# A change to a kernel

A Trainium2 kernel in raw Bass. Each change is traced through the code before it is run; then its result is given, and at the end why.

## The inputs

From the reference program:

~~~python
kernel_name = 'mk_flamingo_gated_d2_seqx_r8_46c3a9'
~~~

The reference program's inputs, by name, type and shape:

~~~text
x: float32 [16, 128, 256]
ctx_2048: float32 [16, 128, 256]
mask_Bx1x2048_fk1: float32 [16, 1, 256]
g_xattn: float32 [2]
g_ffn: float32 [2]
L0_xattn_Wq: float32 [128, 128]
L0_xattn_bq: float32 [128]
L0_xattn_Wk: float32 [128, 128]
L0_xattn_bk: float32 [128]
L0_xattn_Wv: float32 [128, 128]
L0_xattn_bv: float32 [128]
L0_ffn_gate_w: float32 [1024, 256]
L0_ffn_gate_b: float32 [1024]
L0_ffn_val_w: float32 [1024, 256]
L0_ffn_val_b: float32 [1024]
L0_ffn_out_w: float32 [256, 1024]
L0_ffn_out_b: float32 [256]
L1_xattn_q_w: float32 [256, 2048]
L1_xattn_q_b: float32 [2048]
L1_xattn_k_w: float32 [256, 2048]
L1_xattn_k_b: float32 [2048]
L1_xattn_v_w: float32 [256, 2048]
L1_xattn_v_b: float32 [2048]
L1_xattn_ki_w: float32 [256, 2048]
L1_xattn_ki_b: float32 [2048]
L1_xattn_vi_w: float32 [256, 2048]
L1_xattn_vi_b: float32 [2048]
L1_xattn_o_w: float32 [2048, 256]
L1_xattn_o_b: float32 [256]
L1_xattn_nq_s: float32 [2048]
L1_xattn_nkt_s: float32 [2048]
L1_xattn_nki_s: float32 [2048]
L1_ffn_positions: int32 [2, 128]
L1_ffn_ln1_w: float32 [256]
L1_ffn_ln2_w: float32 [256]
L1_ffn_q_w: float32 [3072, 256]
L1_ffn_kv_w: float32 [4160, 256]
L1_ffn_o_w: float32 [256, 2048]
L1_ffn_gate_w: float32 [16, 256]
L1_ffn_w1: float32 [16, 352, 256]
L1_ffn_w2: float32 [16, 256, 176]
L1_ffn_sh_gu_w: float32 [704, 256]
L1_ffn_sh_down_w: float32 [256, 352]
~~~

## The kernel

This version passes the check below. Parts that the changes do not touch are left out, as marked.

~~~python
import numpy as np
from contextlib import ExitStack
import concourse.bass as bass
from concourse import mybir
from concourse.bass import ds
F32 = mybir.dt.float32
F32R = mybir.dt.float32r
BF16 = mybir.dt.bfloat16
ALU = mybir.AluOpType
ACT = mybir.ActivationFunctionType
AX = mybir.AxisListType
P = 128
BATCHES, TOKENS, DIM = 16, 128, 256
KT = DIM // P
NEG = 1.0e6
A_HEADS, A_HD = 16, 8
A_SLOTS = 4
A_TILES = A_HEADS // A_SLOTS
A_ROWS = P // A_SLOTS
A_ROOT = float(A_HD) ** 0.5
# ... lines 21 to 33 left out
    def sem(self, name):
        self.sems.append(self.nc.alloc_semaphore(f"{self.tag}_{name}"))
        return self.sems[-1]
def after(eng, sem, value):
    if not (isinstance(value, int) and value <= 0):
        eng.wait_ge(sem, value)
# ... lines 40 to 51 left out
    x = stack.enter_context(nc.sbuf_tensor("x_sb", [P, BATCHES, DIM], F32))
# ... lines 53 to 62 left out
A_LAG = 24
A_BUFS = 4
# ... lines 65 to 72 left out
        self.ld_w = s.sem("ld_wk"), s.sem("ld_wq")
# ... lines 74 to 89 left out
def attend_channels(nc, res, io, gate, work):
    x_sb, ident = res["x"], res["ident"]
    with ExitStack() as stack:
# ... lines 93 to 95 left out
        wraw = s.sb("wraw", [P, 2 * 512 + P])
        wh = s.sb("wh", [P, 2 * 512 + P], F32R)
        wl = s.sb("wl", [P, 2 * 512 + P], F32R)
# ... lines 99 to 103 left out
        ecst = s.sb("ecst", [4 * BATCHES, 2])
# ... lines 105 to 123 left out
        ks = s.sb("ks", [P, A_BUFS, A_TILES, DIM], F32R)
# ... lines 125 to 127 left out
        PR = 8
        prob = s.sb("prob", [P, PR, 2, DIM])
        early = prob[0:4, :, :, :].rearrange("p a t n -> p (a t n)")
        braw, bhi = early[:, 0:1152], early[:, 1152:2304].bitcast(F32R)
# ... lines 132 to 134 left out
        add = s.sb("add", [P, DIM])
        S1_BANKS = 3
        proj = [s.ps(f"proj{k}", [P, 2, DIM]) for k in range(2)]
        s1 = [s.ps(f"s1_{k}", [P, 2, DIM]) for k in range(S1_BANKS)]
        s2 = [s.ps(f"s2_{k}", [P, 2, DIM]) for k in range(2)]
        out = s.ps("out", [P, 2, DIM])
        ld_w, ld_b, ld_e, ld_g = s.sem("ld_w"), s.sem("ld_b"), s.sem("ld_e"), s.sem("ld_g")
        ld_x, ld_c, ld_m = ([s.sem(f"{n}{k}") for k in range(2)] for n in ("ld_x", "ld_c", "ld_m"))
        w_hi, w_lo, b_hi, b_ext = s.sem("w_hi"), s.sem("w_lo"), s.sem("b_hi"), s.sem("b_ext")
# ... lines 144 to 151 left out
        q_hi, k_hi, v_ready = s.sem("q_hi"), s.sem("k_hi"), s.sem("v_ready")
        q_stack, k_stack = s.sem("q_stack"), s.sem("k_stack")
        s1_psum, max_ready = s.sem("s1_psum"), s.sem("max_ready")
        mT_psum, mT_ready = s.sem("mT_psum"), s.sem("mT_ready")
        m_in = [s.sem(f"m_in{p}") for p in range(2)]
        s2_psum, prob_ready = s.sem("s2_psum"), s.sem("prob_ready")
# ... lines 158 to 162 left out
        U = A_HEADS
        ALL = BATCHES * U
        FIRST = 4
        SLOTS = range(-U, ALL + 4 * U)
        def unit1(t):
            return divmod(t, U) if 0 <= t < ALL else None
        def unit2(t):
            return divmod(t - A_LAG, U) if 0 <= t - A_LAG < ALL else None
        def built(t):
            return t // U + 1 if t // U + 1 < BATCHES else None
# ... lines 173 to 180 stand in the diff
            return (b, rest // 8) if rest % 8 == 0 and 0 <= b < BATCHES else None
        def closed(t):
            b = (t - A_LAG - 30) // U
            return b if (t - A_LAG - 30) % U == 0 and 0 <= b < BATCHES else None
        def prepared(t):
# ... lines 186 to 192 stand in the diff
            return (5 * b + ORDER.index(f"{kind}{part}")) % 2
        def freed(eng, b, kind, part):
            k = 5 * b + ORDER.index(f"{kind}{part}") - 2
            if k < 0:
                return
            pb, i = divmod(k, 5)
            if i < 2:
                eng.wait_ge(q_stack, 2 * pb + i + 1)
            elif i < 4:
                eng.wait_ge(k_stack, 2 * pb + i - 1)
            else:
                eng.wait_ge(v_ready, pb + 1)
        def s1_use(b, u):
            return (U + 1) * b + u + (1 if u >= 2 else 0)
        def s1_free(eng, use):
# ... lines 208 to 212 left out
            else:
                eng.wait_ge(max_ready, min(U * b + (i if i < 2 else i - 1) + 1, ALL))
# ... lines 215 to 219 left out
        with nc.Block() as block:
            @block.sync
            def _(sp):
                lo, rest = slice(0, FIRST), slice(FIRST, BATCHES)
                sp.dma_start(x_sb[:, lo, :], io["x"][lo].rearrange("b p n -> p b n")).then_inc(ld_x[0], 16)
                sp.dma_start(wraw[:, 0:512], io["a_wq4"]).then_inc(ld_w, 16)
                sp.dma_start(wraw[:, 512:1024], io["a_wk4"]).then_inc(ld_w, 16)
# ... lines 227 to 238 stand in the diff
                def maxima(b):
                    sp.wait_ge(mT_ready, b + 1)
                    for r in range(A_SLOTS):
                        row = A_ROWS * r + 27
                        sp.dma_start(qs[row:row + 1, b % A_BUFS, :, :].bitcast(F32),
# ... lines 244 to 269 left out
            def _(pool):
# ... lines 271 to 273 left out
                def centre_x(b):
                    pool.wait_ge(ld_m[b >= FIRST], 16)
# ... lines 276 to 278 left out
                def centre_c(b):
                    pool.wait_ge(ld_m[b >= FIRST], 16)
                    pool.wait_ge(ld_c[b >= FIRST], 16)
# ... lines 282 to 310 left out
                pool.tensor_tensor(rstd[:, 0:FIRST], var[:, 0:FIRST], half[:, 0:FIRST], ALU.pow).then_inc(rstd_ready, 1)
# ... lines 312 to 317 left out
                for t in SLOTS:
# ... lines 319 to 325 left out
                    if t == REST_POW:
                        pool.wait_ge(var_ready, 2)
                        pool.tensor_tensor(rstd[:, FIRST:BATCHES], var[:, FIRST:BATCHES], half[:, FIRST:BATCHES], ALU.pow)\
                            .then_inc(rstd_ready, 1)
                    if closed(t) is not None and closed(t) < BATCHES - 1:
                        close(closed(t))
            @block.scalar
# ... lines 333 to 349 stand in the diff
                    act.activation(xn[:, b % 2, :], x_sb[:, b, :], ACT.Identity, scale=rstd[:, b:b + 1],
                                   bias=nbias[:, b:b + 1]).then_inc(xn_ready, 1)
# ... lines 352 to 356 left out
                def round_piece(b, kind, part):
# ... lines 358 to 361 left out
                    else:
                        act.wait_ge(q_stack, 2 * b + part + 1)
                    act.activation(hi[:, part, :, :], proj[bank_of(b, kind, part)][:, :, :], ACT.Copy).then_inc(hi_s, 1)
                def read_v(b):
# ... lines 366 to 368 left out
                    act.activation(vT[:, b % A_BUFS, :, :, 0:A_HD],
                                   proj[bank_of(b, "v", 0)][:, :, 0:P].rearrange("p t (h d) -> p t h d", h=A_HEADS),
                                   ACT.Copy).then_inc(v_ready, 1)
                def read_maxima(b):
# ... lines 373 to 376 left out
                    act.activation(mT[:, b % 2, :], s1[use % S1_BANKS][0:A_HEADS, 0, :], ACT.Copy, scale=-1.0)\
                        .then_inc(mT_ready, 1)
                def gated_mask(b):
                    act.wait_ge(ld_m[b >= FIRST], 16)
                    after(act, x_done, 3 * (b - 2) + 2)
                    act.activation(tgm[:, b % 2, :], tm[:, b, :], ACT.Copy, scale=tg[:, 0:1]).then_inc(tgm_ready, 1)
                def exponential(w):
                    if w % A_SLOTS == 0:
                        after(act, out_psum, w // A_SLOTS + 1 - PR // A_SLOTS)
# ... lines 386 to 392 stand in the diff
                    if half == 0 and b >= 2:
                        act.wait_ge(sent[b % 2], 128 * (b // 2))
                    act.activation(osb[:, b % 2, 2 * half:2 * half + 2, :], out[:, :, :], ACT.Copy)\
# ... lines 396 to 420 left out
            def _(pe):
                def project(b, kind, part, j):
                    psum_s, k = (q_psum, 0) if kind == "q" else (k_psum, 1)
                    h, l = ((xh, xl), (ch, cl))[k]
                    if j == 0:
                        freed(pe, b, kind, part)
                        pe.wait_ge((xl_ready, cl_ready)[k], b + 1)
                        if b == 0 and k == 0 and part == 0:
                            pe.wait_ge(w_lo, 1)
# ... lines 430 to 451 left out
                def first(b, u, t):
                    j, r = divmod(u, A_SLOTS)
                    rows = slice(A_ROWS * r, A_ROWS * r + A_ROWS)
                    use = s1_use(b, u)
                    if t == 0:
                        if u % 8 == 0:
                            pe.wait_ge(q_stack, 2 * b + u // 8 + 1)
                            pe.wait_ge(k_stack, 2 * b + u // 8 + 1)
# ... lines 460 to 464 left out
                def second(b, v, t):
                    j, r = v // A_SLOTS, (v + 2) % A_SLOTS
                    rows = slice(A_ROWS * r, A_ROWS * r + A_ROWS)
                    w = U * b + v
# ... lines 469 to 476 stand in the diff
                def turn_maxima(b):
                    use = (U + 1) * (b + 1) + 2
                    pe.wait_ge(max_ready, U * (b + 1))
                    s1_free(pe, use)
                    for t in range(2):
                        mm = pe.transpose(s1[use % S1_BANKS][0:A_HEADS, 0, P * t:P * t + P], mx[:, b % 2, t, :], ident[:, :])
                    mm.then_inc(mT_psum, 1)
                def weigh(b, j):
                    pe.wait_ge(prob_ready, U * b + A_SLOTS * (j + 1))
                    if j == 0:
                        pe.wait_ge(v_ready, b + 1)
# ... lines 488 to 498 left out
                def turn_over(bank, count):
                    for n in range(count):
                        pe.matmul(bank, ident[:, :], ident[:, :], start=True, stop=True)
                turn_over(out[:, 0, 0:P], WARM)
                for t in SLOTS:
# ... lines 504 to 513 left out
                    u, b = t % U, built(t)
                    if b is not None:
                        if u in (0, 4, 8, 12):
                            project(b, *PIECES[u], 0)
# ... lines 518 to 533 stand in the diff
                    for n in range(a, b):
                        dve.bn_stats(stats[:, n, :], x_sb[:, n, :]).then_inc(ln_own, 1)
                def condense(a, b, base):
# ... lines 537 to 541 left out
                def mean_bias(a, b, k):
                    dve.wait_ge(rstd_ready, k + 1)
                    dve.scalar_tensor_tensor(nbias[:, a:b], mv[:, a:b, 0], -1.0, rstd[:, a:b], ALU.mult, ALU.mult)\
# ... lines 545 to 565 stand in the diff
                    hi_s, stack_s, k = (q_hi, q_stack, 0) if kind == "q" else (k_hi, k_stack, 1)
                    t = (qs, ks)[k]
                    dve.wait_ge(hi_s, 2 * b + part + 1)
                    after(dve, s2_psum, U * (b - A_BUFS + 1))
                    dve.scalar_tensor_tensor(t[:, b % A_BUFS, 2 * part:2 * part + 2, :], hi[:, part, :, :].bitcast(F32),
                                             cst[:, k:k + 1], proj[bank_of(b, kind, part)][:, :, :],
                                             ALU.mult, ALU.add).then_inc(stack_s, 1)
                def take_max(b, u):
                    dve.wait_ge(s1_psum, U * b + u + 1)
# ... lines 575 to 594 left out
                for t in SLOTS:
# ... lines 596 to 600 left out
                    if t < 0 and u % 4 == 2:
                        n = FIRST + 3 * (u // 4)
                        dve.wait_ge(ld_x[1], 16)
# ... lines 604 to 615 left out
def bit_linear_ffn(nc, res, gate_w, val_w, out_w, bias, bias_part, out_b, gate, blank_rows, work):
    x_sb, ident = res["x"], res["ident"]
    HID = 4 * DIM
    HT = HID // P
    HALF = HID // 2
    FIRST = 4
    POOLED = 4
    with ExitStack() as stack:
        s = Scope(nc, stack, "b")
        raw = s.sb("raw", [P, 3, KT * HID])
# ... lines 626 to 628 left out
        braw = s.sb("braw", [3, 2, HID])
# ... lines 630 to 678 left out
        ld_w = [s.sem(f"ld_w{k}") for k in range(3)]
        ld_b, ld_s = s.sem("ld_b"), s.sem("ld_s")
# ... lines 681 to 702 left out
        with nc.Block() as block:
            @block.sync
            def _(sp):
# ... lines 706 to 719 left out
                slots, results, fill, filled = blank_rows
# ... lines 721 to 1105 left out
GB = 4
GROUPS = BATCHES // GB
QUADS = HEADS // 4
GT = GB * TOKENS
UNITS = GROUPS * 4
def prepare_tokens(nc, x_sb, ident, xn, xTh, xTl, eps, weight=None, centre=False, fetch=None, saved=None):
# ... lines 1112 to 1118 left out
        wb = s.sb("wb", [P, DIM])
# ... lines 1120 to 1205 left out
        FIRST = 4
        SPAN = 4 * TOKENS
        raw, rkb = work.turned_context(), work.key_rows()
# ... lines 1209 to 1224 left out
        ld_c, ld_b = loads
# ... lines 1226 to 1377 left out
                def mean_bias(k, a, b):
                    dve.wait_ge(rstd_ready, k + 1)
                    dve.scalar_tensor_tensor(nbias[:, a:b], mv[:, a:b, 0], -1.0, rstd[:, a:b], ALU.mult, ALU.mult)\
                        .then_inc(nbias_ready, 1)
# ... lines 1382 to 1469 left out
def attend_tokens(nc, tag, x_sb, ident, q_parts, kv_parts, first, cols, gate, rowmul, rqs, nrqs, spare=None):
    normed = cols is not None
    QC = 4 * HD
    with ExitStack() as stack:
# ... lines 1474 to 1483 left out
        if spare is None:
            prob = s.sb("prob", [P, 2, GB, TOKENS])
            pT = s.sb("turned", [P, 2, GB, TOKENS])
        else:
            prob, pT = (spare[:, 2 * GT * k:2 * GT * k + 2 * GT].rearrange("p (n b t) -> p n b t", n=2, b=GB)
# ... lines 1489 to 1507 left out
        ld_o, ld_b = s.sem("ld_o"), s.sem("ld_b")
# ... lines 1509 to 1513 left out
        v_psum, v_ready = s.sem("v_psum"), s.sem("v_ready")
        s_psum, s_read, mx_ready, nb_ready = (s.sem(n) for n in ("s_psum", "s_read", "mx_ready", "nb_ready"))
        exp_ready, rsum_ready, prob_ready = (s.sem(n) for n in ("exp_ready", "rsum_ready", "prob_ready"))
# ... lines 1517 to 1533 left out
        with nc.Block() as block:
# ... lines 1535 to 1561 left out
            def _(act):
# ... lines 1563 to 1585 left out
                def copy_k(t, h):
# ... lines 1587 to 1589 left out
                    if normed:
                        ins = act.activation(o, i_, ACT.Identity, bias=bqk[:, 1, h:h + 1])
                    else:
                        ins = act.activation(o, i_, ACT.Copy)
                    ins.then_inc(k_ready, 1)
                def exponentials(t, k):
                    g_, p = k // 4, k % 2
                    act.wait_ge(nb_ready, t + 1)
                    for b in range(GB):
                        r = GB * g_ + b
                        ins = act.activation(prob[:, p, b, :], prob[:, p, b, :], ACT.Exp, bias=nb[:, p, b:b + 1],
                                             scale=rqs[:, r:r + 1], accum_out=sums[:, p, b:b + 1])
# ... lines 1602 to 1606 left out
                def round_oT(t, k):
                    act.wait_ge(oT_psum, t + 1)
                    after(act, acc_psum, t - 1)
                    if normed:
                        ins = act.activation(oT_h[:, k % 2, :, :], oT_ps[:, :, :], ACT.Identity,
                                             bias=bv[:, k % 4:k % 4 + 1])
                    else:
                        ins = act.activation(oT_h[:, k % 2, :, :], oT_ps[:, :, :], ACT.Copy)
# ... lines 1615 to 1757 left out
            def _(dve):
# ... lines 1759 to 1765 left out
                def scale_k(i, h):
# ... lines 1767 to 1769 left out
                    for n in range(2):
                        for kt in range(KT):
                            ins = dve.tensor_tensor(raw_qk[:, 1, kt, c], raw_qk[:, 1, kt, c], knorm[:, n, c], ALU.mult)
# ... lines 1773 to 1777 left out
                def split_qk(i, h):
                    dve.wait_ge(wqk_hi, i * 4 + h + 1)
                    c = slice(HD * h, HD * h + HD)
                    for kt in range(KT):
                        ins = dve.tensor_tensor(wqkv_l[:, 0:2, kt, c], raw_qk[:, :, kt, c],
# ... lines 1783 to 1798 left out
                def copy_q(t, h):
                    dve.wait_ge(qk_psum, 2 * t + 1)
                    after(dve, s_psum, t - 1)
                    if normed:
                        ins = dve.tensor_scalar(qk[:, h % 2, 0, :], qk_ps[0][:, :], bqk[:, 0, h:h + 1], None, ALU.add)
                    else:
                        ins = dve.tensor_copy(qk[:, h % 2, 0, :], qk_ps[0][:, :])
# ... lines 1806 to 1825 left out
                def rest_oT(t, k):
                    dve.wait_ge(oT_hi, t + 1)
                    o, i_, hi = oT_l[:, k % 2, :, :], oT_ps[:, :, :], oT_h[:, k % 2, :, :].bitcast(F32)
                    if normed:
                        ins = dve.scalar_tensor_tensor(o, i_, bv[:, k % 4:k % 4 + 1], hi, ALU.add, ALU.subtract)
                    else:
                        ins = dve.tensor_tensor(o, i_, hi, ALU.subtract)
# ... lines 1833 to 1860 left out
                if normed:
                    dve.wait_ge(ld_b, 32)
# ... lines 1863 to 1875 left out
                dve.wait_ge(x_added, GROUPS * QUADS)
def text_free_attention(nc, res, work, ctx_in, w, cols, key_norm, out_b, gate):
    x_sb, ident = res["x"], res["ident"]
    with ExitStack() as stack:
# ... lines 1880 to 1886 left out
        first = QuadWeights(nc, stack, "cw", w, key_norm)
        with ExitStack() as inner:
# ... lines 1889 to 1893 left out
            loads = ld_c, ld_b = i.sem("ld_c"), i.sem("ld_b")
            def fetch(sp):
                sp.dma_start(ctx_sb[:, :, 0:DIM], ctx_in.rearrange("b p n -> p b n")).then_inc(ld_c, 16)
                sp.dma_start(ob[:, :], out_b.broadcast_to([P, DIM])).then_inc(ld_b, 16)
                sp.dma_start(g[:, :], gate.broadcast_to([P, 1])).then_inc(ld_b, 16)
# ... lines 1899 to 1902 left out
EXPERTS, EXPERT_HID, SHARED_HID, TOPK = 16, 176, 352, 4
QHD = 192
PAIRS_ALL = BATCHES * TOKENS * TOPK
# ... lines 1906 to 1912 stand in the diff
D_COLS = 2 * DIM
EARLY, SHARED, BEFORE = 5, 9, 12
# ... lines 1915 to 1917 left out
TABLE = 80
PLANE = BATCHES * TOKENS
PLANES = 4
Y_BUFS = 4
class ExpertWeights:
    def __init__(self, nc, stack, w, w2):
# ... lines 1924 to 1926 left out
        self.raw = s.sb("raw", [P, RAW_BUFS, W_COLS])
# ... lines 1928 to 1930 left out
        self.rows = s.sb("rows", [P, X_OWN, ROW])
        self.loose = s.sb("loose", [P, X_LOOSE * ROW])
# ... lines 1933 to 1936 left out
        self.ld_e = [s.sem(f"ld_e{k}") for k in range(RAW_BUFS)]
        self.w_hi, self.w_lo = s.sem("w_hi"), s.sem("w_lo")
    def load(self, sp, e):
        sp.dma_start(self.raw[:, e % RAW_BUFS, :], self.w[e]).then_inc(self.ld_e[e % RAW_BUFS], 16)
# ... lines 1941 to 1949 left out
    def fetched(self, eng, t):
        eng.wait_ge(self.x_in[t % X_SEMS], 16 * (t // X_SEMS + 1))
# ... lines 1952 to 1956 left out
    def split_hi(self, act, big, e):
        act.wait_ge(self.ld_e[e % RAW_BUFS], 16 * (e // RAW_BUFS + 1))
        act.activation(big[:, 2 * W_COLS * e:2 * W_COLS * e + W_COLS], self.raw[:, e % RAW_BUFS, :], ACT.Copy)\
           .then_inc(self.w_hi, 1)
    def split_lo(self, dve, big, e):
        c = 2 * W_COLS * e
        dve.wait_ge(self.w_hi, e + 1)
        dve.tensor_tensor(big[:, c + W_COLS:c + 2 * W_COLS], self.raw[:, e % RAW_BUFS, :],
                          big[:, c:c + W_COLS].bitcast(F32), ALU.subtract).then_inc(self.w_lo, 1)
def sort_and_share(nc, x_sb, ident, first, big, ln2, gate_w, gu_w, down_w, consts, gate, slots, filled):
    PAD = EXPERTS + 4
    DEEP = 8
# ... lines 1969 to 1984 left out
    with ExitStack() as stack:
        s = Scope(nc, stack, "e")
        cons = s.sb("cons", [P, P + BATCHES * TOPK])
        steps = s.sb("steps", [P, EXPERTS * EXPERTS + 3 * TABLE + P])
        g = s.sb("g", [P, 1])
        wb = s.sb("wb", [P, DIM])
# ... lines 1991 to 1998 left out
        rows = first.rows
# ... lines 2000 to 2013 left out
        stairs = s.sb("stairs", [P, EXPERTS, EXPERTS])
        ends = s.sb("ends", [P, EXPERTS])
        base = s.sb("base", [P, EXPERTS])
        place = sh
        first4 = s.sb("first4", [P, BATCHES, 8])
        tile_of = s.sb("tile_of", [P, BATCHES, TOPK])
        lane_of = s.sb("lane_of", [P, BATCHES, TOPK])
# ... lines 2021 to 2026 stand in the diff
        silu = first.loose[:, names_end:names_end + 2 * GT].rearrange("p (a t) -> p a t", a=2)
        hid = silu
# ... lines 2029 to 2041 left out
        consts_set, own, shifted, exp_ready = s.sem("consts_set"), s.sem("own"), s.sem("shifted"), s.sem("exp_ready")
        tanh_ready, tri_ready, chosen_ready = s.sem("tanh_ready"), s.sem("tri_ready"), s.sem("chosen_ready")
# ... lines 2044 to 2049 stand in the diff
        table_own = s.sem("table_own")
        FREED = {n: -(-((n + 1 - EARLY) * 2 * W_COLS) // (2 * KT * GT)) for n in range(EARLY, SHARED)}
        SPLIT_HI = {6: 5, 7: 6, 9: 7, 10: 8}
# ... lines 2053 to 2055 left out
        with nc.Block() as block:
            @block.sync
            def _(sp):
                sp.dma_start(wb[:, :], ln2.broadcast_to([P, DIM])).then_inc(ld_n, 16)
                sp.dma_start(raw_g[:, :, :], gate_w).then_inc(ld_g, 16)
                sp.dma_start(cons[:, :], consts[:, 0:P + BATCHES * TOPK]).then_inc(ld_c, 16)
                sp.dma_start(steps[:, :], consts[:, P + BATCHES * TOPK:]).then_inc(ld_c, 16)
                sp.dma_start(g[:, :], gate.broadcast_to([P, 1])).then_inc(ld_t, 16)
                sp.dma_start(raw_gu[:, :], gu_w).then_inc(ld_s, 16)
                sp.dma_start(raw_d[:, :], down_w).then_inc(ld_s, 16)
                for n in range(RAW_BUFS):
                    first.load(sp, n)
# ... lines 2068 to 2074 stand in the diff
                    first.load(sp, n)
            @block.gpsimd
            def _(pool):
# ... lines 2078 to 2181 left out
            def _(act):
# ... lines 2183 to 2186 left out
                    act.activation(silu[r, t % 2, :], g_ps[t % 2][r, :], ACT.Silu).then_inc(silu_ready, 1)
                def round_hid(t):
                    r = slice(0, width(t % SH_TILES))
# ... lines 2190 to 2195 stand in the diff
                    act.wait_ge(turned_psum, m + 1)
                    act.activation(xTh[m // PG][:, :, 2 * P * (m % PG):2 * P * (m % PG) + 2 * P],
                                   turned[m % 4][:, :, :, :].rearrange("p k b t -> p k (b t)"), ACT.Copy).then_inc(x_hi, 1)
                act.wait_ge(ld_s, 32)
                act.activation(gu_hf, raw_gu[:, :], ACT.Copy).then_inc(sh_hi, 1)
                act.activation(d_hf, raw_d[:, :], ACT.Copy).then_inc(sh_hi, 1)
                act.wait_ge(ld_c, 32)
                act.activation(tri[:, :], cons[:, 0:P], ACT.Copy).then_inc(tri_ready, 1)
                act.wait_ge(shifted, 1)
                act.activation(e[:, :, 0:EXPERTS], sh[:, :, :], ACT.Exp).then_inc(exp_ready, 1)
                act.wait_ge(ld_t, 16)
                act.activation(first.tg[:, :], g[:, :], ACT.Tanh).then_inc(tanh_ready, 1)
                for n in range(EARLY):
# ... lines 2209 to 2216 stand in the diff
                round_hid(UNITS_S - 1)
                act.wait_ge(u_psum, UNITS_S)
                for n in range(SHARED, BEFORE):
                    first.split_hi(act, big, n)
# ... lines 2221 to 2224 left out
            def _(dve):
                links = [0]
                def chained(ins):
                    links[0] += 1
                    ins.then_inc(own, 1)
# ... lines 2230 to 2233 left out
                def rest_x(m):
                    dve.wait_ge(x_hi, m + 1)
                    cols = slice(2 * P * (m % PG), 2 * P * (m % PG) + 2 * P)
                    dve.tensor_tensor(xTl[m // PG][:, :, cols], turned[m % 4][:, :, :, :].rearrange("p k b t -> p k (b t)"),
                                      xTh[m // PG][:, :, cols].bitcast(F32), ALU.subtract).then_inc(x_lo, 1)
# ... lines 2239 to 2254 left out
                times = steps[:, squared:squared + TABLE]
# ... lines 2256 to 2298 left out
                dve.tensor_tensor(d_lf, raw_d[:, :], d_hf.bitcast(F32), ALU.subtract).then_inc(sh_lo, 1)
# ... lines 2300 to 2303 left out
                dve.tensor_tensor(sh[:, :, :], logits[:, :, :], mx[:, :].unsqueeze(2).broadcast_to([P, BATCHES, EXPERTS]),
                                  ALU.subtract).then_inc(shifted, 1)
                dve.wait_ge(exp_ready, 1)
                dve.wait_ge(consts_set, 4)
                for b in range(BATCHES):
                    ins = dve.max(top[:, b, :], e[:, b, 0:EXPERTS])
# ... lines 2310 to 2312 left out
                for b in range(BATCHES):
                    ins = dve.match_replace(rep[:, b, :], top[:, b, :], e[:, b, :], -2.0)
# ... lines 2315 to 2339 left out
                for b in range(BATCHES):
                    ins = dve.max(first4[:, b, :], place[:, b, :])
                chained(ins)
                chained(dve.tensor_scalar(tile_of[:, :, :], first4[:, :, 0:TOPK], 1.0 / P, -64.5 / P, ALU.mult, ALU.add))
                chained(dve.tensor_scalar(tile_of[:, :, :], tile_of[:, :, :], ROUND, None, ALU.add))
                chained(dve.tensor_scalar(tile_of[:, :, :], tile_of[:, :, :], ROUND, None, ALU.subtract))
                chained(dve.scalar_tensor_tensor(lane_of[:, :, :], tile_of[:, :, :], -float(P), first4[:, :, 0:TOPK],
                                                 ALU.mult, ALU.add))
                def locate(b):
# ... lines 2349 to 2358 stand in the diff
                                              ALU.mult, ALU.add))
                    chained(dve.tensor_scalar(wanted[:, 0, :], wanted[:, 0, :], 0.0, None, ALU.max))
                    chained(dve.tensor_scalar(wanted[:, 1, :], wanted[:, 0, :], 1.0 / PLANE, -(PLANE / 2 + 0.5) / PLANE,
# ... lines 2362 to 2396 left out
                dve.wait_ge(x_added, GROUPS)
def routed_experts(nc, x_sb, ident, first, big, before, slots, results, out):
    D_BUFS = 8
    with ExitStack() as stack:
# ... lines 2401 to 2406 left out
        hT = s.sb("hTs", [HALF_HID, 2, 2, P])
        ysb = s.sb("ysb", [P, Y_BUFS, DIM])
# ... lines 2409 to 2418 stand in the diff
        y_ps = [s.ps(f"y{k}", [P, 512]) for k in range(2)]
        sent = [s.sem(f"sent{k}") for k in range(Y_BUFS)]
# ... lines 2421 to 2426 left out
        planes_in = [s.sem(f"planes_in{n}_{k}") for n in range(GROUPS) for k in range(PLANES)]
        added, stored = s.sem("added"), s.sem("stored")
# ... lines 2429 to 2432 left out
        def rows_by(t):
            return min(NT, X_AHEAD + (t + 1) * (NT - X_AHEAD) // (NT - X_SEMS - 1))
        def all_sent(eng):
            for k in range(Y_BUFS):
# ... lines 2437 to 2443 stand in the diff
            def _(sp):
                def store(n):
                    b = slice(GB * n, GB * n + GB)
                    sp.wait_ge(added, PLANES * (n + 1))
                    sp.dma_start(out[b].rearrange("b p n -> p b n"), x_sb[:, b, :]).then_inc(stored, 16)
                for g_ in range(GROUPS):
                    after(sp, x_kept, g_)
                    sp.dma_start(x0[:, :, :], before[GB * g_:GB * g_ + GB].rearrange("b p n -> p b n")).then_inc(ld_x0, 16)
# ... lines 2452 to 2463 stand in the diff
                for t in range(X_EARLY, X_AHEAD):
                    first.gather(pool, slots, t, X_SEMS)
                for t in range(NT):
                    pool.wait_ge(y_copied, t + 1)
                    pool.indirect_dma_start(results[:, :], bass.IndirectOffsetOnAxis(first.dest[:, t:t + 1], 0),
# ... lines 2469 to 2474 left out
            def _(act):
# ... lines 2476 to 2479 left out
                def copy_y(t):
                    act.wait_ge(y_psum, t + 1)
                    after(act, sent[t % Y_BUFS], 16 * (t // Y_BUFS))
                    act.activation(ysb[:, t % Y_BUFS, :], y_ps[t % 2][:, 0:DIM], ACT.Copy).then_inc(y_copied, 1)
                def copy_h(t):
                    act.wait_ge(hT_psum, t + 1)
                    after(act, y_psum, t - 1)
                    act.activation(hT[:, t % 2, :, :], hT_ps[t % 2][0:HALF_HID, 0:2, :], ACT.Copy).then_inc(hT_ready, 1)
                def round_x(t):
                    act.wait_ge(xT_psum, t + 1)
                    after(act, gu_psum, t - 1)
                    act.activation(xh[:, t % 2, :, :], xT_ps[t % 2][:, 0:KT, :], ACT.Copy).then_inc(x_hi, 1)
                for i in range(-2, NT + 2):
# ... lines 2493 to 2497 left out
                        copy_h(i - 1)
                    if 0 <= i + 2 < NT:
# ... lines 2500 to 2506 stand in the diff
            def _(pe):
                def turn_x(t):
# ... lines 2509 to 2559 left out
            def _(dve):
# ... lines 2561 to 2573 left out
                def rest_x(t):
                    dve.wait_ge(x_hi, t + 1)
                    dve.tensor_tensor(xl[:, t % 2, :, :], xT_ps[t % 2][:, 0:KT, :], xh[:, t % 2, :, :].bitcast(F32),
                                      ALU.subtract).then_inc(x_lo, 1)
# ... lines 2578 to 2591 left out
                dve.wait_ge(x_kept, GROUPS)
                for n in range(GROUPS):
                    b = slice(GB * n, GB * n + GB)
# ... lines 2595 to 2601 stand in the diff
    scale = float(QHD) ** -0.5
    with ExitStack() as inner:
        s = Scope(nc, inner, "d0")
        xTh = s.sb("xTh", [P, KT, BATCHES * TOKENS], F32R)
        xTl = s.sb("xTl", [P, KT, BATCHES * TOKENS], F32R)
        s1 = Scope(nc, inner, "d1")
# ... lines 2608 to 2610 left out
        saved, blank = s1.sem("saved"), s1.sem("blank")
        with nc.Block() as block:
# ... lines 2613 to 2616 left out
            def _(pool):
                pool.memset(causal[:, :, :], 0.0).then_inc(blank, 1)
                pool.memset(rqs[:, :], scale).then_inc(blank, 1)
                pool.memset(nrqs[:, :], -scale).then_inc(blank, 1)
# ... lines 2621 to 2629 left out
    with ExitStack() as middle:
        m = Scope(nc, middle, "w")
        big = m.sb("all", [P, EXPERTS * 2 * W_COLS], F32R)
        first = ExpertWeights(nc, middle, expert_w, expert_d)
        sort_and_share(nc, x_sb, ident, first, big, ln2, gate_w, gu_w, down_w, consts, gate, slots, filled)
        routed_experts(nc, x_sb, ident, first, big, before, slots, results, out)
def gated_layers(nc, io, out):
    with ExitStack() as stack:
# ... lines 2638 to 2640 left out
        slots = nc.dram_tensor("token_rows", (1 + BATCHES * TOKENS, ROW), F32, kind="Internal").ap()
        results = nc.dram_tensor("slot_results", (PLANES * PLANE + Y_BUFS * P, DIM), F32, kind="Internal").ap()
# ... lines 2643 to 2652 left out
def lay_out(inputs):
# ... lines 2654 to 2668 left out
    rows = np.zeros((4, 2, A_TILES * A_SLOTS, A_ROWS), np.float32)
# ... lines 2670 to 2713 left out
    out["d_expert_d"] = w2.transpose(0, 2, 1).reshape(EXPERTS, 2, HALF_HID, DIM).transpose(2, 0, 1, 3)\
        .reshape(HALF_HID, EXPERTS * D_COLS)
    out["d_gu_w"] = sh.reshape(2, SHARED_HID, KT, P).transpose(3, 0, 2, 1).reshape(P, -1)
    down = np.zeros((SH_TILES * SH_ROWS, DIM), sd.dtype)
    down[:SHARED_HID] = sd.T
# ... lines 2719 to 2725 stand in the diff
                            np.arange(TABLE, dtype=np.float32), lane + 1])
    out["d_consts"] = np.concatenate([below, label, np.tile(steps, (P, 1)),
                                      -1 - spill, spill], 1).astype(np.float32)
    out["d_fill"] = np.zeros((Y_BUFS * P, ROW), np.float32)
    return {n: np.ascontiguousarray(v) for n, v in out.items()}
def kernel(**inputs):
# ... lines 2732 to 2735 left out
    io = {n: nc.dram_tensor(f"in_{n}", a.shape, mybir.dt.from_np(a.dtype), kind="ExternalInput").ap()
# ... lines 2737 to 2741 left out
~~~

## The check

Each version is built for the chip and then run in the instruction-level simulator with its race detector on. The run must end, and the outputs must be finite and agree with the reference within bounds. A version can fail by a data race, a semaphore race, a deadlock, NaN or inf, wrong values, a read of memory that it has not written, or a refusal by the build. The simulator fills memory that was never written with NaN and refuses most reads of bytes that still belong to an earlier tile.

## Change 1, to the kernel above

~~~diff
--- before.py
+++ after.py
@@ -173,8 +173,15 @@
         def turned(t):
             b = t // U - 1
             return b if t % U == 1 and 0 <= b < BATCHES else None
+        LAST = ALL + 2 - A_LAG
+        late = s2 + s1
+        def s2_bank(w):
+            return s2[w % 2] if w < LAST else late[(w - LAST + LAST % 2) % len(late)]
+        SLOW = LAST // A_SLOTS * A_SLOTS
         def weighed(t):
             w = t - A_LAG - 2
+            if w >= SLOW:
+                w -= 2
             return (w // U, w % U // A_SLOTS) if 0 <= w < ALL and w % A_SLOTS == A_SLOTS - 1 else None
         def copied(t):
             b, rest = divmod(t - A_LAG - 10, U)
@@ -186,7 +193,7 @@
             b = t // U + 2
             return b if 2 <= b < BATCHES else None
         PIECES = {0: ("q", 0), 4: ("q", 1), 8: ("k", 0), 12: ("k", 1), 14: ("v", 0)}
-        WARM = 48
+        WARM = 40
         REST_POW, REST_BIAS = 12, 20
         ORDER = ("q0", "q1", "k0", "k1", "v0")
         def bank_of(b, kind, part):
@@ -227,12 +234,12 @@
                 sp.dma_start(wraw[:, 1024:1152], io["a_wv"]).then_inc(ld_w, 16)
                 sp.dma_start(cst[:, :], io["a_consts"]).then_inc(ld_w, 16)
                 sp.dma_start(g[:, :], gate.broadcast_to([P, 1])).then_inc(ld_g, 16)
-                sp.dma_start(x_sb[:, rest, :], io["x"][rest].rearrange("b p n -> p b n")).then_inc(ld_x[1], 16)
                 sp.wait_ge(m_parts, 1)
                 sp.wait_ge(blank_ext, 2)
                 for k in range(4):
                     sp.dma_start(mext[k:k + 1, :].rearrange("o (b n) -> o b n", n=DIM).bitcast(F32),
                                  mparts[BATCHES * k:BATCHES * k + BATCHES, :].bitcast(F32)).then_inc(m_ext, 16)
+                sp.dma_start(x_sb[:, rest, :], io["x"][rest].rearrange("b p n -> p b n")).then_inc(ld_x[1], 16)
                 sp.dma_start(ctx_sb[:, rest, :], io["ctx"][rest].rearrange("b p n -> p b n")).then_inc(ld_c[1], 16)
                 sp.dma_start(tm[:, rest, :].rearrange("p b n -> p (b n)"),
                              io["mask"][:, FIRST * DIM:].broadcast_to([P, (BATCHES - FIRST) * DIM])).then_inc(ld_m[1], 16)
@@ -333,17 +340,17 @@
             def _(act):
                 lo = slice(0, FIRST)
                 act.dma_start(mraw[:, :], io["mask4"]).then_inc(ld_e, 16)
-                act.dma_start(ecst[:, :], io["a_econsts"]).then_inc(ld_b, 16)
+                act.dma_start(ecst[:, :], io["a_econsts"]).then_inc(ld_e, 16)
+                act.dma_start(braw[:, :], io["a_bias"]).then_inc(ld_b, 16)
                 act.dma_start(tm[:, lo, :].rearrange("p b n -> p (b n)"),
                               io["mask"][:, 0:FIRST * DIM].broadcast_to([P, FIRST * DIM])).then_inc(ld_m[0], 16)
                 act.dma_start(ctx_sb[:, lo, :], io["ctx"][lo].rearrange("b p n -> p b n")).then_inc(ld_c[0], 16)
-                act.dma_start(braw[:, :], io["a_bias"]).then_inc(ld_b, 16)
-                act.wait_ge(ld_e, 16)
+                act.wait_ge(ld_e, 32)
                 act.activation(mhi[:, :], mraw[:, :], ACT.Copy).then_inc(m_hi, 1)
-                act.wait_ge(ld_b, 32)
-                act.activation(bhi[:, :], braw[:, :], ACT.Copy).then_inc(b_hi, 1)
                 act.wait_ge(ld_w, 16 * 4)
                 act.activation(wh[:, :], wraw[:, :], ACT.Copy).then_inc(w_hi, 1)
+                act.wait_ge(ld_b, 16)
+                act.activation(bhi[:, :], braw[:, :], ACT.Copy).then_inc(b_hi, 1)
                 def normal_x(b):
                     act.wait_ge(nbias_ready, 2 if b >= FIRST else 1)
                     after(act, xm_ready, b - 1)
@@ -386,7 +393,7 @@
                     if w == 0:
                         act.wait_ge(b_ext, 1)
                     act.wait_ge(s2_psum, w + 1)
-                    act.activation(prob[:, w % PR, :, :], s2[w % 2][:, :, :], ACT.Exp, scale=1.0 / A_ROOT)\
+                    act.activation(prob[:, w % PR, :, :], s2_bank(w)[:, :, :], ACT.Exp, scale=1.0 / A_ROOT)\
                         .then_inc(prob_ready, 1)
                 def copy_out(b, half):
                     act.wait_ge(out_psum, A_TILES * b + 2 * half + 2)
@@ -469,8 +476,13 @@
                     if t == 0:
                         if v == 0:
                             pe.wait_ge(m_in[b % 2], 64 * (b // 2 + 1))
-                        after(pe, prob_ready, w - 1)
-                    mm = pe.matmul(s2[w % 2][:, t, :], ks[rows, b % A_BUFS, j, P * t:P * t + P],
+                        if w < LAST + 2:
+                            after(pe, prob_ready, w - 1)
+                        elif w < LAST + len(late):
+                            pe.wait_ge(mT_ready, BATCHES)
+                        else:
+                            pe.wait_ge(prob_ready, w - len(late) + 1)
+                    mm = pe.matmul(s2_bank(w)[:, t, :], ks[rows, b % A_BUFS, j, P * t:P * t + P],
                                    qs[rows, b % A_BUFS, j, :], start=True, stop=True)
                     if t == 1:
                         mm.then_inc(s2_psum, 1)
@@ -518,16 +530,6 @@
                             project(b, *PIECES[u], 1)
                         if u == 14:
                             project_v(b)
-                    if t < 0 and u % 4:
-                        turn_over(out[:, 0, 0:P], 1)
-                    if 0 <= t < A_LAG:
-                        turn_over(out[:, 0, 0:P], 1 + (t + 1) % 2)
-                    if t == ALL:
-                        pe.wait_ge(q_stack, 2 * BATCHES)
-                        pe.wait_ge(k_stack, 2 * BATCHES)
-                        pe.wait_ge(v_ready, BATCHES)
-                    if ALL <= t < ALL + A_LAG and t % 2 == 0:
-                        turn_over(proj[0][:, 0, 0:P], 1)
             @block.vector
             def _(dve):
                 def measure(a, b):
@@ -545,21 +547,21 @@
                         .then_inc(nbias_ready, 1)
                 dve.memset(vT[:, :, :, :, :], 0.0).then_inc(vT_blank, 1)
                 dve.wait_ge(m_hi, 1)
-                dve.wait_ge(ld_e, 16)
-                dve.wait_ge(ld_b, 32)
+                dve.wait_ge(ld_e, 32)
                 dve.scalar_tensor_tensor(mparts[:, :], mhi[:, :].bitcast(F32), ecst[:, 1:2], mraw[:, :],
                                          ALU.mult, ALU.add).then_inc(m_parts, 1)
                 dve.wait_ge(ld_x[0], 16)
                 measure(0, FIRST)
                 condense(0, FIRST, 0)
+                dve.wait_ge(w_hi, 1)
+                dve.wait_ge(ld_w, 16 * 4)
+                dve.tensor_tensor(wl[:, :], wraw[:, :], wh[:, :].bitcast(F32), ALU.subtract).then_inc(w_lo, 1)
+                mean_bias(0, FIRST, 0)
                 dve.wait_ge(b_hi, 1)
+                dve.wait_ge(ld_b, 16)
                 dve.wait_ge(blank_ext, 2)
                 dve.scalar_tensor_tensor(bext[0:4, :], bhi[:, :].bitcast(F32), ecst[0:4, 0:1], braw[:, :],
                                          ALU.mult, ALU.add).then_inc(b_ext, 1)
-                mean_bias(0, FIRST, 0)
-                dve.wait_ge(w_hi, 1)
-                dve.wait_ge(ld_w, 16 * 4)
-                dve.tensor_tensor(wl[:, :], wraw[:, :], wh[:, :].bitcast(F32), ALU.subtract).then_inc(w_lo, 1)
                 dve.wait_ge(vT_blank, 1)
                 dve.memset(vT[:, :, :, :, A_HD:2 * A_HD], 1.0).then_inc(ones_set, 1)
                 def stack_piece(b, kind, part):
@@ -1906,7 +1908,7 @@
 SLOT_TILES = PAIRS_ALL // P + EXPERTS - 1
 ROW = DIM + EXPERTS
 X_OWN, X_LOOSE = BATCHES, 16
-X_EARLY, X_AHEAD, X_BUFS = 28, 36, 44
+X_EARLY, X_AHEAD, X_BUFS = 24, 34, 44
 X_SEMS = 8
 HALF_HID = EXPERT_HID // 2
 W_COLS = KT * 2 * EXPERT_HID
@@ -2021,6 +2023,8 @@
         lanes_end, names_end = DEEP * TOPK * P // 2, DEEP * TOPK * (P + TABLE) // 2
         in_lane = first.loose[:, 0:lanes_end].bitcast(BF16).rearrange("p (n k c) -> p n k c", n=DEEP, k=TOPK)
         named = first.loose[:, lanes_end:names_end].bitcast(BF16).rearrange("p (n k c) -> p n k c", n=DEEP, k=TOPK)
+        in_tile = [a.bitcast(BF16)[:, 0:TOPK * TABLE].rearrange("p (k c) -> p k c", k=TOPK)
+                   for a in (wb[:, :], stairs[:, :, :].rearrange("p a b -> p (a b)"))]
         wanted = sel[:, :, :].rearrange("p b e -> p (b e)")[:, 0:2 * TABLE].rearrange("p (v c) -> p v c", v=2)
         passed = s.sb("passed", [P, TABLE, EXPERTS + 1], BF16)
         owner = s.sb("owner", [1, TABLE])
@@ -2044,6 +2048,7 @@
         c_psum, n_psum = s.sem("c_psum"), s.sem("n_psum")
         meta_ready, sh_hi, sh_lo = s.sem("meta_ready"), s.sem("sh_hi"), s.sem("sh_lo")
         lane_ready, named_ready = s.sem("lane_ready"), s.sem("named_ready")
+        tile_ready = s.sem("tile_ready")
         found_psum, ids_ready, rows_stored = s.sem("found_psum"), s.sem("ids_ready"), s.sem("rows_stored")
         g_psum, u_psum, silu_ready, hid_ready = s.sem("g_psum"), s.sem("u_psum"), s.sem("silu_ready"), s.sem("hid_ready")
         hid_hi, hid_lo, acc_psum, x_added = s.sem("hid_hi"), s.sem("hid_lo"), s.sem("acc_psum"), s.sem("x_added")
@@ -2068,7 +2073,8 @@
                 sp.dma_start(first.down[:, :], first.w2).then_inc(first.ld_d, 16)
                 sp.wait_ge(meta_ready, 1)
                 sp.wait_ge(xn_ready, BATCHES)
-                sp.dma_start(slots[1:1 + BATCHES * TOKENS, :].rearrange("(b p) c -> p b c", p=P), rows[:, :, :])\
+                sp.dma_start(slots[1:1 + BATCHES * TOKENS, :].rearrange("(g p b) c -> p g b c", g=GROUPS, b=GB),
+                             rows[:, :, :].rearrange("p (g b) c -> p g b c", b=GB))\
                     .then_inc(rows_stored, 16)
                 for n in range(RAW_BUFS, EXPERTS):
                     sp.wait_ge(first.w_lo, n - RAW_BUFS + 1)
@@ -2190,6 +2196,13 @@
                     act.wait_ge(hid_ready, t + 1)
                     after(act, acc_psum, t - 1)
                     act.activation(hid_h[r, t % 2, :], hid[r, t % 2, :], ACT.Copy).then_inc(hid_hi, 1)
+                def name(b):
+                    act.wait_ge(tile_ready, b + 1)
+                    after(act, found_psum, b - DEEP + 1)
+                    for k in range(TOPK):
+                        c = P + b + BATCHES * k
+                        ins = act.activation(named[:, b % DEEP, k, :], in_tile[b % 2][:, k, :], ACT.Copy, scale=cons[:, c:c + 1])
+                    ins.then_inc(named_ready, 1)
                 act.wait_ge(ld_g, 16)
                 act.activation(gw[:, :, 0, :], raw_g[:, :, :], ACT.Copy).then_inc(gw_hi, 1)
                 for m in range(PAIRS):
@@ -2209,8 +2222,14 @@
                     first.split_hi(act, big, n)
                 for t in range(UNITS_S):
                     gates(t)
+                    if t < GROUPS:
+                        name(GB * t)
+                        name(GB * t + 1)
                     if t >= 1:
                         round_hid(t - 1)
+                    if t < GROUPS:
+                        name(GB * t + 2)
+                        name(GB * t + 3)
                     if t in SPLIT_HI:
                         act.wait_ge(u_psum, SH_TILES * FREED[SPLIT_HI[t]])
                         first.split_hi(act, big, SPLIT_HI[t])
@@ -2349,10 +2368,9 @@
                     after(dve, found_psum, b - DEEP + 1)
                     dve.tensor_tensor(in_lane[:, b % DEEP, :, :], lane_of[:, b, :].unsqueeze(2).broadcast_to([P, TOPK, P]),
                                       lanes.unsqueeze(1).broadcast_to([P, TOPK, P]), ALU.is_equal).then_inc(lane_ready, 1)
-                    for k in range(TOPK):
-                        ins = dve.tensor_scalar(named[:, b % DEEP, k, :], times, tile_of[:, b, k:k + 1], cons[:, P + b + BATCHES * k:][:, 0:1],
-                                                ALU.is_equal, ALU.mult)
-                    ins.then_inc(named_ready, 1)
+                    after(dve, named_ready, b - 1)
+                    dve.tensor_tensor(in_tile[b % 2], tile_of[:, b, :].unsqueeze(2).broadcast_to([P, TOPK, TABLE]),
+                                      times.unsqueeze(1).broadcast_to([P, TOPK, TABLE]), ALU.is_equal).then_inc(tile_ready, 1)
                 def identify():
                     dve.wait_ge(found_psum, BATCHES)
                     chained(dve.tensor_scalar(wanted[:, 0, :], f_ps.bitcast(mybir.dt.int32), 2.0 ** -16, 1.0 - LABEL,
@@ -2409,10 +2427,8 @@
         weighed = s.sb("weighed", [P, 2, EXPERTS])
         wd = s.sb("wd", [P, D_BUFS])
         x0 = s.sb("x0", [P, GB, DIM])
-        worn = [x0[:, :, :].rearrange("p b c -> p (b c)")]
-        worn += [first.loose[:, GB * DIM * k:GB * DIM * (k + 1)] for k in range(4)]
-        worn += [first.raw[:, :, :].rearrange("p b c -> p (b c)")[:, GB * DIM * k:GB * DIM * (k + 1)] for k in range(3)]
-        pl = [a.rearrange("p (b c) -> p b c", b=GB) for a in worn]
+        pl = [big[:, GB * DIM * k:GB * DIM * (k + 1)].bitcast(F32).rearrange("p (b c) -> p b c", b=GB)
+              for k in range(GROUPS * PLANES)]
         xT_ps = [s.ps(f"xT{k}", [P, 2 * KT, P]) for k in range(2)]
         gu_ps = [s.ps(f"gu{k}", [P, 512]) for k in range(2)]
         hT_ps = [s.ps(f"hT{k}", [P, 4, P]) for k in range(2)]
@@ -2437,7 +2453,7 @@
                 eng.wait_ge(sent[k], 16 * len(range(k, NT, Y_BUFS)))
         def load_plane(eng, n, k):
             a = PLANE * k + GT * n
-            eng.dma_start(pl[PLANES * (n % 2) + k], results[a:a + GT, :].rearrange("(b p) c -> p b c", p=P))\
+            eng.dma_start(pl[PLANES * n + k], results[a:a + GT, :].rearrange("(p b) c -> p b c", b=GB))\
                .then_inc(planes_in[PLANES * n + k], 16)
         with nc.Block() as block:
             @block.sync
@@ -2452,12 +2468,10 @@
                 all_sent(sp)
                 sp.wait_ge(x_kept, GROUPS)
                 for n in range(GROUPS):
-                    after(sp, added, PLANES * (n - 1))
                     load_plane(sp, n, 0)
                     load_plane(sp, n, 1)
-                    if n >= 1:
-                        store(n - 1)
-                store(GROUPS - 1)
+                for n in range(GROUPS):
+                    store(n)
                 sp.wait_ge(stored, 16 * GROUPS)
             @block.gpsimd
             def _(pool):
@@ -2500,7 +2514,6 @@
                         round_x(i + 2)
                 all_sent(act)
                 for n in range(GROUPS):
-                    after(act, added, PLANES * (n - 1))
                     load_plane(act, n, 2)
                     load_plane(act, n, 3)
             @block.tensor
@@ -2595,7 +2608,7 @@
                     for k in range(PLANES):
                         dve.wait_ge(planes_in[PLANES * n + k], 16)
                         after(dve, added, PLANES * n + k)
-                        dve.tensor_tensor(x_sb[:, b, :], x_sb[:, b, :], pl[PLANES * (n % 2) + k], ALU.add).then_inc(added, 1)
+                        dve.tensor_tensor(x_sb[:, b, :], x_sb[:, b, :], pl[PLANES * n + k], ALU.add).then_inc(added, 1)
 def expert_layer(nc, res, w, ln1, gate_w, ln2, gu_w, down_w, expert_w, expert_d, consts, slots, results, filled, gate, out):
     x_sb, ident = res["x"], res["ident"]
     before = nc.dram_tensor("x_before", (BATCHES, TOKENS, DIM), F32, kind="Internal").ap()
@@ -2719,7 +2732,9 @@
     out["d_down_w"] = down.reshape(SH_TILES, SH_ROWS, DIM).transpose(1, 0, 2).reshape(SH_ROWS, -1)
     lane = np.arange(P, dtype=np.float32)
     below = (lane[:, None] < lane[None, :]).astype(np.float32)
-    label = (2.0 ** np.arange(BATCHES * TOPK))[None, :] * (1 + lane[:, None] / P)
+    k_, b_, l_ = np.meshgrid(np.arange(TOPK), np.arange(BATCHES), np.arange(P), indexing="ij")
+    place = PLANE * k_ + GT * (b_ // GB) + GB * l_ + b_ % GB
+    label = (2.0 ** (place // P) * (1 + place % P / P)).reshape(BATCHES * TOPK, P).T
     tiles = np.arange(TABLE)
     spill = PLANES * PLANE + P * (tiles % Y_BUFS)[None, :] + lane[:, None]
     steps = np.concatenate([np.tril(np.ones((EXPERTS, EXPERTS), np.float32)).ravel(),
~~~

### Trace

1. Hunks in order.
 - `weighed`, `s2_bank`, `LAST`, `SLOW`: the last s2 units rotate over s2+s1 (5 banks).
 - WARM 48 to 40.
 - The x rest load moves behind the mext DMAs.
 - ACT queue: ecst moves from ld_b to ld_e; braw and bhi are reordered.
 - `exponential` and `second` use `s2_bank`, with new waits.
 - Filler matmuls and their three waits are removed.
 - DVE prologue: wl comes before bext.
 - X_EARLY/X_AHEAD become 24/34.
 - `in_tile` is placed over wb and stairs; `tile_ready` is added.
 - The slots row layout becomes (g p b).
 - ACT `name(b)` writes `named`; DVE writes `in_tile`.
 - `pl` moves into `big`, 16 planes; the `added` waits are dropped.
 - The label constants are remapped.

2. Constants. U=16, ALL=256, A_LAG=24, so LAST=234 and SLOW=232. `late` = [s2_0, s2_1, s1_0, s1_1, s1_2]. w=234 gives index (0+0)%5=0, s2_0; 235 s2_1; 236 s1_0; 237 s1_1; 238 s1_2; 239 s2_0; 255 gives 21%5=1, s2_1. w=233 used s2_1, so parity continues.

3. Bank reuse. For w=234 and 235, `after(pe, prob_ready, w - 1)` gives 233 and 234, so units 232 and 233 have been read. For w=239, `w - len(late) + 1`=235 means prob of unit 234 is done, the former user of s2_0. For w=240, 236 covers unit 235. For w=241, 237 covers unit 236 in s1_0. Each reuse closes.

4. Are the s1 banks free at w=236..238? The s1 uses are 0..271, plus the turn of maxima for b=15 at use 17*16+2=274. Uses 272 and 273 do not occur (s1_use(15,15)=255+15+1=271). Bank of 274 is 274%3=1; uses 269, 270, 271 are banks 2, 0, 1. The wait `mT_ready >= 16` follows ACT's read of the last turn. The turn waits `max_ready >= U*(b+1)` = 256, so every DVE maximum has finished. All s1 readers are covered, and ACT's own read is covered by mT_ready.

5. Can that wait hang? `turned(t)` gives b=15 when t=257. Unit w=236 comes at t=260 on PE, so the turn is issued before it. On ACT, `exponential(w)` must not stand ahead of `read_maxima(15)` for w>=236. The ACT slot loop is left out; read_maxima follows the turn near t=257 and exponential(236) comes at about t=260 or later. Already `second(b=15, v=0)`, w=240, needs m_in and hence mT_ready 16, at t=264. The new need is four slots earlier. The turn at 257 needs only DVE maxima of units up to 255, which do not depend on w>=236. ACT at exponential(235) needs s2_psum 236, which precedes the wait. The printed lines close no cycle.

6. `weighed` change. For t where w=t-26<232 the old mapping holds; w=231 occurs at t=257. From t=258, w=232 becomes 230, and 230%4=2 gives None; at t=259 w becomes 231 again, and 231%4==3. Does `weigh(14,1)` therefore run twice? At t=257, w=231 is below SLOW, so it returns (14,1). At t=259, w=233, which is >=232, becomes 231 and returns (14,1) again. Unit 231: 231//16=14, 231%16=7, 7//4=1, 7%4==3.

7. Is a second weigh(14,1) harmful? `w >= SLOW` is tested before the subtraction, and 233 passes it, so the double call is real. The order of weigh against second in a slot does not matter. SLOW=234//4*4=232 is a multiple of 4, and 231 is the last unit of its group, so the duplicate cannot be avoided by alignment.

8. What does weigh do? Its visible waits are `prob_ready >= U*b + 4*(j+1)`=232, already met. The middle lines are left out, but ACT waits `out_psum` with `A_TILES * b + 2 * half + 2`, so weigh must increment out_psum once per (b,j), and 64 calls are expected. A 65th shifts the count by one from b=14, j=1 onward. `copy_out(14,0)` waits 58, reached by j=0 (57) and j=1 (58); the duplicate makes 59.

9. Consequence. j takes half of `out` ([P, 2, DIM], two tiles per half copy). The duplicate rewrites out[:,1,:] after out_psum is 58, while `copy_out(14,0)` is released by 58. `copied(t)` fires for t-34 in multiples of 8, so copy_out(14,0) is issued in slot 266 by `copied`, if rest counts from b=14: t=34+224=258 or thereabouts. The rewriting PE matmul has a wait on the old contents, if any, that names a previous half copy already met. ACT reading `out` at 258 and PE writing it at 259 are then unordered in one PSUM bank.

10. The later counts. weigh(14,2) is issued at w'=235, t=263; weigh(14,3) at t=267. With the extra increment, `copy_out(14,1)` waits 60, met after j=2 (count 60) instead of j=3. ACT could read half 1 before j=3 is accumulated. `exponential(w)` waits `out_psum >= w//4 + 1 - 2`, which also passes one group early. No printed line restores the count. The end of the range stays reachable: w'=255 occurs at t=283, inside SLOTS (to 319), so nothing starves.

11. Is the old caller guarded otherwise? The PE call site is in the left-out lines 504 to 513; a plain `if weighed(t)` call is the ordinary form, but it could not be confirmed. ACT or DVE might also use `weighed`; unseen.

12. ACT/DVE prologue. ld_e now counts mraw and ecst and every reader waits 32. bhi waits ld_b 16 and braw is its only increment; DVE's bext needs ecst, covered by the earlier ld_e wait. w_hi is ahead of b_hi on both engines. braw lives in `prob`; exponential(0) waits b_ext. The moved x load increments ld_x[1] alone.

13. Removed filler: the waits on q_stack, k_stack and v_ready guarded only proj[0] filler writes, which go too.

14. Experts. in_tile needs TOPK*TABLE=320 bf16 =640 bytes; wb is 1024 and stairs 1024. wb is read while xn is formed, and stairs before `ends`, both earlier on the dispatching path as far as printed. DVE waits named_ready b-1 before rewriting slot b%2; ACT waits tile_ready b+1. `name` keeps `found_psum, b - DEEP + 1`. Names run four per t for t<4, all 16, before t=5; FREED splits come at t 6 and up. The label map agrees with the slot rows: place = 2048k + 512g + 4l + b%4, and load_plane reads "(p b)" in that order; label length 64 tiles gives 2^63, fitting fp32.

15. pl: 16*1024=16384 columns of big; 16*2*704=22528 exist. The loads wait all_sent, and SP's also x_kept; all_sent implies every y tile and so every weight read finished. `store(n)` waits added 4(n+1). Closes.

16. Forecast: the riskiest place is the repeated weigh(14,1) at t=257 and t=259. It shifts out_psum, and PE's rewrite of `out`, with its early-released copies, is unordered with ACT. The race detector would meet it before output values are compared. The remaining doubt is the hidden call site.

Verdict before the run: it fails with a data race (chance of passing: 14 in 100).

### Result

The version failed with a data race.

~~~text
PsumBankConflict: PSUM bank conflict (core 0): Activation READ(a_out) and the earlier PE WRITE(a_out) both use PSUM bank 7, partitions 0-31, and nothing orders them: the earlier instruction is PE instruction #2167 and engine Activation is only synchronized with PE instructions through #2158.
Prior Instruction I-4873 :  PE Matmult out=[dt.float32@a_out_set+256:[[512, 32], [1, 256]]] in=[dt.float32@a_prob_set+3328:[[4096, 128], [1, 256]], dt.float32@a_vT_set+2592:[[4096, 128], [1, 32]]] start_tensor_calc=False stop_tensor_calc=True tile_size=(128, 32) tile_position=(0, 0) 
Current Instruction I-1793 : ACT Activation wait:S[a_sent0]>=896 out=[dt.float32@a_osb_set:[[2048, 128], [1, 512]]] in=[dt.float32@a_out_set:[[512, 128], [1, 512]], 0, 1, 0] func=ActivationFunctionType.Copy  update:S[a_out_copied]++1
~~~

## Trying a fix

Step 6 found it: `weighed` returns (14, 1) at t=257 and t=259. The message's Activation instruction waits a_sent0>=896 = 128*7, so it is `copy_out(14, 0)`; PE #2167 writes a_out+256, the j=1 half, beyond synchronized #2158. A repair must suppress only the repeat.

~~~diff
--- before.py
+++ after.py
@@ -182,5 +182,5 @@
             w = t - A_LAG - 2
             if w >= SLOW:
-                w -= 2
+                w = max(w - 2, SLOW)
             return (w // U, w % U // A_SLOTS) if 0 <= w < ALL and w % A_SLOTS == A_SLOTS - 1 else None
         def copied(t):
~~~

Slots 258 to 260 now map to 232, which closes no group; 261 gives 233 and 263 gives 235, so (14, 2) follows once and `out_psum` totals 64. The two-slot delay stays. `copy_out(14, 1)` at t=266 now waits for a weigh at t=267, which needs only exponentials up to 239, likely issued by t=263. Remaining risk: a fault in the expert layer's overlays or hidden waits that this race concealed. Chance of passing: 80 in 100.

The patched version passed the check.

The run confirms that one call for (14, 1) clears the conflict; the patched version was not run on a chip. The patch cures the fault and adds no wait. It keeps the delay and every other part of the change. `copied` keeps its offset of 10, so from `copy_out(14, 1)` on the late copies stand one slot before the weigh that they need. Moving them later is another place to adjust, not a required repair. The total of 64 for `out_psum` and the slot of the exponentials rest on left-out lines.

## Why change 1 failed

The deciding rule is in the code: each (b, j) must be weighed exactly once, because the waits count `out_psum`. Before the change `weighed` subtracted the same amount in every slot, so no unit could repeat.

A chip could be harmed: the Trainium skill's page "PSUM — Partial Sum Buffer" says that a TensorE write and a ScalarE read in one bank and quadrant at the same time raise `PSUM_COLLISION`, and that the read mostly gets wrong data.

The trace in hindsight. The cause was reached. Steps 6 to 9 decided it, step 6 by running t=257 and t=259. Step 9 is false in "copy_out(14,0) is issued in slot 266": t - 34 = 224 gives slot 258, as its own later words half say. Step 7 is too broad in "cannot be avoided by alignment": it holds for a threshold that is a multiple of four, but a threshold of `LAST` = 234 would map 234 to 232 and repeat no closing unit.

The call site in step 11 and the body of `weigh` in step 8 rested on left-out lines; the message's offset confirms that the j=1 half of the bank is rewritten. Step 10's early releases follow from the same extra call, and the patched version does not have them. The passing run also found no fault in the bank rotation, prologue, `in_tile` and plane changes in the simulator. The lifetimes of stairs and wb in step 14 rested partly on unseen lines.

To carry over. When a slot-to-unit mapping is delayed from some point on, evaluate it over the slots on both sides of the switch and check that every unit for which work is issued, here each one that closes a group, comes out exactly once, since the counting semaphores assume it. Other units may repeat: the patch gives 232 in three slots, and that issues nothing.
